# Mamba selective-scan mixer with layer norm, then a quantised feed-forward layer

A Trainium2 kernel in raw Bass, and a series of changes to it. Each change is traced through the code, then its result is given.

The mixer phase handles 16 chunks of 512 tokens that alternate between two sequences. Each chunk runs 32 steps: the scalar engine forms decays into four PSUM banks, the pool engine forms `dbu`, the vector engine scans into `h`, and the tensor engine transposes `h` so that the vector engine can add it into `yt`. Slots between these steps carry the projections, convolution and softplus of the next chunk, the `z` projection of the current one, and the output projection and layer norm of the previous one; the projections pass through two shared `G` banks. Every engine has its own instruction stream, and counting semaphores, whose values in the mixer `Chunk.count` computes per chunk, order reads and writes between and within engines. A second phase quantises the feed-forward weights and runs two matmuls, a residual add and a layer norm per chunk.

## The inputs

The reference program's inputs, by name, type and shape:

~~~text
L0_attn_hidden_states: float32 [2, 4096, 512]
L0_attn_in_proj_w: float32 [2048, 512]
L0_attn_conv_w: float32 [1024, 1, 4]
L0_attn_conv_b: float32 [1024]
L0_attn_x_proj_w: float32 [96, 1024]
L0_attn_dt_proj_w: float32 [1024, 64]
L0_attn_dt_proj_b: float32 [1024]
L0_attn_A_log: float32 [1024, 16]
L0_attn_D: float32 [1024]
L0_attn_out_proj_w: float32 [512, 1024]
L0_ffn_W1: float32 [2048, 512]
L0_ffn_b1: float32 [2048]
L0_ffn_W2: float32 [512, 2048]
L0_ffn_b2: float32 [512]
~~~

## The kernel

This version passes the check below. Parts that the changes do not touch are left out, as marked.

~~~python
from contextlib import ExitStack
import concourse.bass as bass
from concourse import mybir
F32 = mybir.dt.float32
F32R = mybir.dt.float32r
ALU = mybir.AluOpType
ACT = mybir.ActivationFunctionType
AX = mybir.AxisListType
P = 128
BATCH, SEQ, DM = 2, 4096, 512
DI, NS, KC, DTR = 1024, 16, 4, 64
DFF = 2048
TC = 512
CHUNKS = BATCH * SEQ // TC
CPB = SEQ // TC
NB = DI // P
KM = DM // P
TB = TC // P
HB = NB // 2
XD = DTR + 2 * NS
NJ = DFF // P
EPS_LN = 1e-5
EPS_Q = 1e-5
ONE_UP = 1.0 + 2.0 ** -23
STEPS = 2 * NS
class Chunk:
    def __init__(self, i, j, bases=None):
        self.i, self.j, self.par, self.bases = i, j, j % 2, bases
    def count(self, per_chunk, count):
        base = self.bases[per_chunk] if self.bases else self.i * (2 * per_chunk)
        return base + (self.j * per_chunk + count)
    def token(self):
        return self.i * TC + (self.par * SEQ + self.j // 2 * TC)
    def near(self, d):
        return Chunk(self.i, self.j + d, self.bases)
def wait(eng, sem, chunk, per_chunk, count):
    value = chunk.count(per_chunk, count)
    if not isinstance(value, int) or value > 0:
        eng.wait_ge(sem, value)
def walk(eng, body):
# ... lines 41 to 45 left out
    body(Chunk(CHUNKS // 2 - 1, 1), False, True)
KINDS = {"x": NB, "z": NB, "xd": 1, "ct": 1, "dt": NB, "y": NB, "o": TB}
CONV_STEP = 16
SLOTS = {}
for _tb in range(TB):
    for _s in range(8):
        SLOTS[_s, _tb] = [("x", _s, (_tb,))]
    for _s in range(8, 16):
        SLOTS[_s, _tb] = [("o", (_s - 8) // 2, (_s % 2 * TB + _tb,))]
SLOTS[CONV_STEP, 1] = [("z", 0, tuple(range(KM))), ("z", 1, tuple(range(KM))), ("xd", 0, tuple(range(NB)))]
SLOTS[17, 0] = [("ct", 0, ())]
DT_AT = {17: (0,), 18: (1, 2), 19: (3, 4), 20: (5, 6), 21: (7,)}
for _s, _tiles in DT_AT.items():
    for _n, _i in enumerate(_tiles):
        SLOTS.setdefault((_s, _n), []).append(("dt", _i, ()))
Z_AT = {18: 2, 20: 3, 22: 4, 24: 5, 26: 6, 27: 7}
for _s, _i in Z_AT.items():
    if _s in DT_AT:
        SLOTS[_s, 2], SLOTS[_s, 3] = [("z", _i, (0, 1))], [("z", _i, (2, 3))]
    else:
        for _tb in range(TB):
            SLOTS[_s, _tb] = [("z", _i, (_tb,))]
LN_STEP = 23
Z_SILU_STEP = STEPS - 1
SP_STEP = {19 + 2 * q: q for q in range(4)}
CONV_DONE = [(i // 2) * 2 * KC + 2 * (KC - 1) + i % 2 + 1 for i in range(NB)]
RESIDUAL_STEP = {10 + 2 * tb: tb for tb in range(TB)}
def banks():
    order = [("y", i) for i in range(NB)]
    for s in range(STEPS):
        for tb in range(TB):
            for kind, i, _ in SLOTS.get((s, tb), []):
                if (kind, i) not in order:
                    order.append((kind, i))
    return {name: n % 2 for n, name in enumerate(order)}
BANK = banks()
def mixer_phase(nc, x_tm, x_cm, w_in, conv_w, conv_b, w_xp, w_dt, b_dt, a_log, d_skip, w_out, b_rows, x1):
    ctx = ExitStack()
    with ctx:
        def sb(name, shape, dt=F32):
            return ctx.enter_context(nc.sbuf_tensor(name, shape, dt))
        def sem(name):
            return ctx.enter_context(nc.semaphore(name))
        win = sb("win", [P, 2, KM, P])
        wout = sb("wout", [P, NB, DM])
        wxp = sb("wxp", [P, NB, XD])
        wdt = sb("wdt", [DTR, DI])
        ident = sb("ident", [P, P])
        cw = sb("cw", [P, NB, KC])
        cb = sb("cb", [P, NB])
        bdt = sb("bdt", [P, NB])
        dsk = sb("dsk", [P, NB])
        aneg = sb("aneg", [P, NB, NS])
        minus1 = sb("minus1", [P, 1])
        ones = sb("ones_hb", [P, HB])
        epsln = sb("epsln", [P, 1])
        xt = sb("xt", [P, KM, TC])
        xres = sb("xres", [P, TB, DM])
        xpad = sb("xpad", [P, NB, KC - 1 + TC])
        hist = sb("hist", [P, 2, NB, KC - 1])
        x = sb("x", [P, 2, NB, TC])
        z = sb("z", [P, NB, TC])
        dt = sb("dt", [P, 2, NB, TC])
        dtx = sb("dtx", [P, NB, TC])
        yt = sb("yt", [P, TB, DI])
        bb = sb("bb", [P, 2, TC])
        dbu = sb("dbu", [P, 2, 2, TC])
        h = sb("h", [P, 2, HB, TC])
        carry = sb("carry", [P, 2, NS, NB])
        xdbl = sb("xdbl", [XD, TC])
        ct = sb("ct", [P, 2, TB, XD])
# ... lines 117 to 120 left out
        def quarter(q):
            return slice(2 * q, 2 * q + 2)
        def t2(q):
            return xpad[:, 2 * (q % 2):2 * (q % 2) + 2, KC - 1:]
        def t3(q):
            return xpad[:, HB + 2 * (q % 2):HB + 2 * (q % 2) + 2, KC - 1:]
        G = [ctx.enter_context(nc.psum_tensor(f"gemm{i}", [P, 512], F32)) for i in range(2)]
        DA = [ctx.enter_context(nc.psum_tensor(f"decay{i}", [P, TC], F32)) for i in range(4)]
        HT = [ctx.enter_context(nc.psum_tensor(f"ht{i}", [P, 512], F32)) for i in range(2)]
# ... lines 130 to 136 left out
        x1_out = sem("x1_out")
        consts_set = sem("consts_set")
        ident_zero = sem("ident_zero")
        ident_set = sem("ident_set")
# ... lines 141 to 163 left out
        scanned = sem("scanned")
        carried = sem("carried")
        ht_full = sem("ht_full")
        y_added = sem("y_added")
# ... lines 168 to 174 left out
        N_WEIGHTS = 7
        SCANS = NS * NB
        DBUS = NS * HB
        ADDS = STEPS * TB
        def wait_full(eng, kind, chunk, i):
            wait(eng, full[kind], chunk, KINDS[kind], i + 1)
        def wait_read(eng, kind, chunk, i):
            wait(eng, read[kind], chunk, KINDS[kind], i + 1)
        block = ctx.enter_context(nc.Block())
        @block.sync
        def _(sp):
            def load_xt(token, kind):
                sp.dma_start(xt[:, :, :], x_cm.rearrange("(k p) t -> p k t", p=P)[:, :, bass.ds(token, TC)])\
                    .then_inc(xt_in[kind], 16)
            def load_win(kind, i):
                block_of = i + (NB if kind == "z" else 0)
                sp.dma_start(win[:, i % 2, :, :], w_in[block_of]).then_inc(win_in[kind][i % 2], 16)
            def load_bb(c, n):
                wait(sp, dbu_ready, c, DBUS, (n - 1) * HB)
                sp.dma_start(bb[:, n % 2, :], b_rows[c.par, n:n + 1, :].to_broadcast([P, TC])).then_inc(bb_in[n % 2], 16)
            def store_b(f):
                wait_read(sp, "xd", f, 0)
                sp.dma_start(b_rows[f.par, :, :], xdbl[DTR:DTR + NS, :]).then_inc(b_out, 16)
            def store_x1(p, token):
                wait(sp, x1_ready, p, 1, 1)
                sp.dma_start(x1[bass.ds(token, TC), :].rearrange("(a p) e -> p a e", p=P), xres[:, :, :])\
                    .then_inc(x1_out, 16)
            def load_x(p, token):
                wait(sp, x1_out, p, 16, 0)
                sp.dma_start(xres[:, :, :], x_tm[bass.ds(token, TC), :].rearrange("(a p) e -> p a e", p=P))\
                    .then_inc(x_in, 16)
# ... lines 206 to 220 left out
            def chunk(c, is_first, is_last):
                p, f = c.near(-1), c.near(1)
                fixed = isinstance(c.i, int)
                tok_c, tok_f, tok_p = (t if fixed else sp.snap(t) for t in (c.token(), f.token(), p.token()))
                if not is_last:
                    if is_first:
                        wait_full(sp, "x", c, NB - 1)
                    else:
                        wait_full(sp, "z", p, NB - 1)
                    load_xt(tok_f, "x")
                    load_win("x", 0)
                    load_win("x", 1)
                wait(sp, b_out, c, 16, 16)
                load_bb(c, 0)
                load_bb(c, 1)
                if not is_first:
                    load_x(p, tok_p)
                if not is_last:
                    for i in range(2, NB):
                        wait_full(sp, "x", f, i - 2)
                        load_win("x", i)
                        if i % 2 == 0:
                            load_bb(c, i // 2 + 1)
                    wait_full(sp, "x", f, NB - 1)
                else:
                    for n in range(2, 5):
                        load_bb(c, n)
                    wait_full(sp, "z", p, NB - 1)
                load_xt(tok_c, "z")
                load_win("z", 0)
                load_win("z", 1)
                for n in range(5, 10):
                    load_bb(c, n)
                for i in (2, 3):
                    wait_full(sp, "z", c, i - 2)
                    load_win("z", i)
                if not is_last:
                    store_b(f)
                for i, n in ((4, 10), (5, 11), (6, 12), (7, 13)):
                    load_bb(c, n)
                    wait_full(sp, "z", c, i - 2)
                    load_win("z", i)
                load_bb(c, 14)
                load_bb(c, 15)
                if not is_first:
                    store_x1(p, tok_p)
            walk(sp, chunk)
            last = Chunk(CHUNKS // 2 - 1, 1)
            load_x(last, last.token())
            store_x1(last, last.token())
            wait(sp, x1_out, last, 16, 16)
        @block.gpsimd
        def _(pool):
            nc.gpsimd.memset(ones[:, :], 1.0).then_inc(consts_set, 1)
            nc.gpsimd.memset(minus1[:, :], -1.0).then_inc(consts_set, 1)
            nc.gpsimd.memset(epsln[:, :], EPS_LN).then_inc(consts_set, 1)
            nc.gpsimd.memset(ident[:, :], 0.0).then_inc(ident_zero, 1)
            pool.wait_ge(consts_set, 3)
            pool.wait_ge(ident_zero, 1)
            nc.gpsimd.affine_select(out=ident[:, :], in_=ident[:, :], compare_op=ALU.not_equal, fill=1.0,
                                    base=0, pattern=[[-1, P]], channel_multiplier=1).then_inc(ident_set, 1)
            def gate(p, i):
                if i == 0:
                    wait(pool, z_ready, p, NB, NB)
                wait_read(pool, "y", p, i)
                nc.gpsimd.tensor_tensor(x[:, p.par, i, :], x[:, p.par, i, :], z[:, i, :], ALU.mult).then_inc(gated, 1)
            def save_state(c, s):
                n, hf = s // 2, s % 2
                wait(pool, scanned, c, SCANS, (s + 1) * HB)
                last = h[:, hf, :, TC - 1]
                nc.gpsimd.tensor_tensor(carry[:, c.par, n, hf * HB:(hf + 1) * HB], last, ones[:, :], ALU.mult)\
                    .then_inc(carried, 1)
            def chunk(c, is_first, is_last):
                for s in range(STEPS):
                    n, hf = s // 2, s % 2
                    if s >= 2:
                        save_state(c, s - 2)
                    elif not is_first:
                        save_state(c.near(-1), STEPS - 2 + s)
                    if hf == 0:
                        wait(pool, bb_in[n % 2], c, NS // 2 * 16, (n // 2 + 1) * 16)
                    for q in (2 * hf, 2 * hf + 1):
                        m = n * HB + q
                        if n == 0:
                            wait(pool, dtx_ready, c, 4, q + 1)
                        wait(pool, scanned, c, SCANS, 2 * (m - 1))
                        nc.gpsimd.tensor_tensor(dbu[:, m % 2, :, :], dtx[:, quarter(q), :],
                                                bb[:, n % 2:n % 2 + 1, :].to_broadcast([P, 2, TC]),
                                                ALU.mult).then_inc(dbu_ready, 1)
                    if 1 <= s <= NB and not is_first:
                        gate(c.near(-1), s - 1)
            walk(pool, chunk)
            for i in range(NB):
                gate(Chunk(CHUNKS // 2 - 1, 1), i)
        @block.scalar
        def _(act):
            act.wait_ge(alog_in, 16)
            nc.scalar.activation(aneg[:, :, :], aneg[:, :, :], ACT.Exp).then_inc(a_exp, 1)
            act.wait_ge(weights_in, 16 * N_WEIGHTS)
            act.wait_ge(consts_set, 3)
            act.wait_ge(a_set, 1)
            def decay(c, s, j):
                n, hf = s // 2, s % 2
                k = s * HB + j
                i = hf * HB + j
                if n == 0 and j % 2 == 0:
                    wait(act, dt_ready, c, 4, i // 2 + 1)
                wait(act, scanned, c, SCANS, k - 3)
                nc.scalar.activation(DA[k % 4][:, :], dt[:, c.par, i, :], ACT.Exp, scale=aneg[:, i, n:n + 1])\
                    .then_inc(decay_ready, 1)
            def take_x(f, i):
                wait_full(act, "x", f, i)
                nc.scalar.activation(xpad[:, i, KC - 1:], G[BANK["x", i]][:, :], ACT.Copy).then_inc(read["x"], 1)
            def silu_x(f, blocks):
                for i in blocks:
                    wait(act, conv_step, f, NB * KC, CONV_DONE[i])
                    nc.scalar.activation(x[:, f.par, i, :], x[:, f.par, i, :], ACT.Silu).then_inc(x_ready, 1)
            def take_xd(f):
                wait_full(act, "xd", f, 0)
                nc.scalar.activation(xdbl[:, :], G[BANK["xd", 0]][0:XD, :], ACT.Copy).then_inc(read["xd"], 1)
            def take_ct(f):
                wait_full(act, "ct", f, 0)
                nc.scalar.activation(ct[:, f.par, :, :],
                                     G[BANK["ct", 0]][:, 0:TB * XD].rearrange("p (a e) -> p a e", e=XD),
                                     ACT.Copy).then_inc(read["ct"], 1)
            def take_dt(f, i):
                wait_full(act, "dt", f, i)
                nc.scalar.activation(dt[:, f.par, i, :], G[BANK["dt", i]][:, :], ACT.Identity, bias=bdt[:, i:i + 1])\
                    .then_inc(read["dt"], 1)
            def softplus_e(f, q):
                if q == 0:
                    wait(act, hist_saved, f, 1, 1)
                wait_read(act, "dt", f, 2 * q + 1)
                nc.scalar.activation(t2(q), dt[:, f.par, quarter(q), :], ACT.Abs).then_inc(abs_ready, 1)
                wait(act, abs_ready, f, 4, q + 1)
                nc.scalar.activation(t2(q), t2(q), ACT.Exp, scale=-1.0).then_inc(e_ready, 1)
            def softplus_ln(f, q):
                wait(act, u_ready, f, 4, q + 1)
                if q >= 2:
                    wait(act, dt_ready, f, 4, q - 1)
                nc.scalar.activation(t3(q), t2(q), ACT.Ln).then_inc(l1_ready, 1)
                wait(act, l1_ready, f, 4, q + 1)
                nc.scalar.activation(t3(q), t3(q), ACT.Ln)
                nc.scalar.activation(t2(q), t2(q), ACT.Ln, bias=minus1[:, :]).then_inc(l23_ready, 1)
            def softplus_abs(f, q):
                wait(act, s1_ready, f, 4, q + 1)
                nc.scalar.activation(t2(q), dt[:, f.par, quarter(q), :], ACT.Abs).then_inc(abs2_ready, 1)
            def softplus_exp(f, q):
                wait(act, s_ready, f, 4, q + 1)
                nc.scalar.activation(t3(q), t3(q), ACT.Exp).then_inc(log1p_ready, 1)
# ... lines 371 to 375 left out
            def silu_z(c):
                wait_read(act, "z", c, NB - 1)
                for i in range(NB):
                    nc.scalar.activation(z[:, i, :], z[:, i, :], ACT.Silu).then_inc(z_ready, 1)
# ... lines 380 to 390 left out
            for i in range(NB):
                take_dt(first, i)
            for q in range(5):
                if q < 4:
                    softplus_e(first, q)
                    softplus_ln(first, q)
                    softplus_abs(first, q)
                if q:
                    softplus_exp(first, q - 1)
            for j in range(HB):
                decay(first, 0, j)
            def chunk(c, is_first, is_last):
                p, f = c.near(-1), c.near(1)
                for s in range(STEPS):
                    for j in range(HB):
                        if s + 1 < STEPS:
                            decay(c, s + 1, j)
                        elif not is_last:
                            decay(f, 0, j)
                        if j == 1 and not is_last:
                            if s - 2 in SP_STEP:
                                softplus_abs(f, SP_STEP[s - 2])
                            if s - 1 in SP_STEP:
                                softplus_ln(f, SP_STEP[s - 1])
                        if j >= 2 and not is_last:
                            for i in DT_AT.get(s - 1, ())[j - 2:j - 1]:
                                take_dt(f, i)
                        if j == 2 and not is_last:
                            if s - 3 in SP_STEP:
                                softplus_exp(f, SP_STEP[s - 3])
                            if s in SP_STEP:
                                softplus_e(f, SP_STEP[s])
                    if s == CONV_STEP:
                        for i in range(HB):
                            if i < 2:
                                take_z(c, i)
                            if not is_last:
                                silu_x(f, (2 * i, 2 * i + 1))
                        if not is_last:
                            take_xd(f)
                    if not is_last:
                        if 1 <= s <= NB:
                            take_x(f, s - 1)
                        if s == CONV_STEP + 2:
                            take_ct(f)
                    if s - 1 in Z_AT:
                        take_z(c, Z_AT[s - 1])
                    if s == LN_STEP + 1 and not is_first:
                        norm_scale(p)
                    if s == Z_SILU_STEP:
                        silu_z(c)
# ... lines 442 to 444 left out
        def _(dve):
            dve.wait_ge(a_exp, 1)
            nc.vector.tensor_scalar(aneg[:, :, :], aneg[:, :, :], -1.0, None, ALU.mult).then_inc(a_set, 1)
            nc.vector.memset(hist[:, :, :, :], 0.0).then_inc(state_zero, 1)
            nc.vector.memset(carry[:, :, :, :], 0.0).then_inc(state_zero, 1)
            dve.wait_ge(weights_in, 16 * N_WEIGHTS)
            dve.wait_ge(state_zero, 2)
            def conv(f):
                wait(dve, hist_saved, f, 1, -1)
                nc.vector.tensor_copy(xpad[:, :, 0:KC - 1], hist[:, f.par, :, :]).then_inc(hist_put, 1)
                wait_full(dve, "o", f.near(-2), TB - 1)
                wait(dve, hist_put, f, 1, 1)
                for i in range(0, NB, 2):
                    for k in range(KC - 1, -1, -1):
                        for e in (i, i + 1):
                            if k == KC - 1:
                                wait_read(dve, "x", f, e)
                                ins = nc.vector.tensor_scalar(x[:, f.par, e, :], xpad[:, e, k:k + TC], cw[:, e, k:k + 1],
                                                              cb[:, e:e + 1], ALU.mult, ALU.add)
                            else:
                                wait(dve, conv_step, f, NB * KC, i * KC + 2 * (KC - 2 - k) + (e - i) + 1)
                                ins = nc.vector.scalar_tensor_tensor(x[:, f.par, e, :], xpad[:, e, k:k + TC],
                                                                     cw[:, e, k:k + 1], x[:, f.par, e, :],
                                                                     ALU.mult, ALU.add)
                            ins.then_inc(conv_step, 1)
                nc.vector.tensor_copy(hist[:, f.par, :, :], xpad[:, :, TC:]).then_inc(hist_saved, 1)
            def softplus_u(f, q):
                wait(dve, e_ready, f, 4, q + 1)
                nc.vector.tensor_scalar(t2(q), t2(q), 1.0, ONE_UP, ALU.add, ALU.max).then_inc(u_ready, 1)
            def softplus_ratio(f, q):
                wait(dve, l23_ready, f, 4, q + 1)
                nc.vector.tensor_tensor(t3(q), t3(q), t2(q), ALU.subtract).then_inc(s1_ready, 1)
            def softplus_s(f, q):
                wait(dve, abs2_ready, f, 4, q + 1)
                nc.vector.tensor_tensor(t3(q), t3(q), t2(q), ALU.subtract).then_inc(s_ready, 1)
            def softplus_sum(f, q):
                wait(dve, log1p_ready, f, 4, q + 1)
                nc.vector.scalar_tensor_tensor(dt[:, f.par, quarter(q), :], dt[:, f.par, quarter(q), :], 0.0, t3(q),
                                               ALU.max, ALU.add).then_inc(dt_ready, 1)
            def softplus(f, s):
                if s - 2 in SP_STEP:
                    softplus_ratio(f, SP_STEP[s - 2])
                if s - 1 in SP_STEP:
                    softplus_u(f, SP_STEP[s - 1])
                if s - 3 in SP_STEP:
                    softplus_s(f, SP_STEP[s - 3])
                if s - 4 in SP_STEP:
                    softplus_sum(f, SP_STEP[s - 4])
            def make_dtx(f, q):
                wait(dve, dt_ready, f, 4, q + 1)
                if q == 0:
                    wait(dve, x_ready, f, NB, NB)
                nc.vector.tensor_tensor(dtx[:, quarter(q), :], dt[:, f.par, quarter(q), :], x[:, f.par, quarter(q), :],
                                        ALU.mult).then_inc(dtx_ready, 1)
            def scan(c, s, j):
                n, hf = s // 2, s % 2
                if j == 0:
                    wait(dve, ht_full, c, ADDS, (s - 1) * TB)
                    wait(dve, carried, c, STEPS, s - 1)
                k = s * HB + j
                i = hf * HB + j
                wait(dve, decay_ready, c, SCANS, k + 1)
                if j % 2 == 0:
                    wait(dve, dbu_ready, c, DBUS, k // 2 + 1)
                nc.vector.tensor_tensor_scan(h[:, hf, j, :], DA[k % 4][:, :], dbu[:, k // 2 % 2, j % 2, :],
                                             carry[:, c.par, n, i:i + 1], ALU.mult, ALU.add).then_inc(scanned, 1)
            def add_to_y(c, s, tb):
                n, hf = s // 2, s % 2
                q = s * TB + tb
                wait(dve, ht_full, c, ADDS, q + 1)
                dst = yt[:, tb, hf * 512:hf * 512 + 512]
                cc = ct[:, c.par, tb, DTR + NS + n:DTR + NS + n + 1]
                if n == 0:
                    ins = nc.vector.tensor_scalar(dst, HT[q % 2][:, :], cc, None, ALU.mult)
                else:
                    wait(dve, y_added, c, ADDS, q - 2 * TB + 1)
                    ins = nc.vector.scalar_tensor_tensor(dst, HT[q % 2][:, :], cc, dst, ALU.mult, ALU.add)
                ins.then_inc(y_added, 1)
            def skip(p, i):
                wait_full(dve, "y", p, i)
                nc.vector.scalar_tensor_tensor(x[:, p.par, i, :], x[:, p.par, i, :], dsk[:, i:i + 1],
                                               G[BANK["y", i]][:, :], ALU.mult, ALU.add).then_inc(read["y"], 1)
            def residual(p, tb):
                if tb == 0:
# ... lines 529 to 541 left out
            def norm_apply(p):
                wait(dve, rstd_ready, p, 1, 1)
                for tb in range(TB):
                    ins = nc.vector.tensor_scalar(xres[:, tb, :], xres[:, tb, :], mv[:, tb, 0:1], rstd[:, tb:tb + 1],
                                                  ALU.subtract, ALU.mult)
                ins.then_inc(x1_ready, 1)
            first = Chunk(0, 0)
            conv(first)
            for q in range(5):
                if q < 4:
                    softplus_u(first, q)
                    softplus_ratio(first, q)
                    softplus_s(first, q)
                if q:
                    softplus_sum(first, q - 1)
                    make_dtx(first, q - 1)
            def chunk(c, is_first, is_last):
                p, f = c.near(-1), c.near(1)
                for s in range(STEPS):
                    for j in range(HB):
                        scan(c, s, j)
                        if s:
                            add_to_y(c, s - 1, j)
                        elif not is_first:
                            add_to_y(p, STEPS - 1, j)
                        if j == 0 and not is_last:
                            softplus(f, s)
                    if not is_first:
                        if s == 0:
                            for i in range(NB):
                                skip(p, i)
                        if s in RESIDUAL_STEP:
                            residual(p, RESIDUAL_STEP[s])
                        if s == LN_STEP:
                            norm_sums(p)
                        if s == LN_STEP + 2:
                            norm_apply(p)
                    if not is_last:
                        if s == CONV_STEP:
                            conv(f)
                        if s >= STEPS - 2:
                            for q in range(2 * (s % 2), 2 * (s % 2) + 2):
                                make_dtx(f, q)
            walk(dve, chunk)
            last = Chunk(CHUNKS // 2 - 1, 1)
            for tb in range(TB):
                add_to_y(last, STEPS - 1, tb)
            for i in range(NB):
                skip(last, i)
            for tb in range(TB):
                residual(last, tb)
            norm_sums(last)
            norm_apply(last)
        @block.tensor
        def _(pe):
            pe.wait_ge(ident_set, 1)
# ... lines 598 to 624 left out
            def dt_proj(f, i, room):
                room("dt", f, i)
                nc.tensor.matmul(G[BANK["dt", i]][:, :], wdt[:, i * P:(i + 1) * P], xdbl[0:DTR, :], start=True,
                                 stop=True).then_inc(full["dt"], 1)
# ... lines 629 to 646 left out
            def transpose_h(c, s, tb):
                q = s * TB + tb
                if tb == 0:
                    wait(pe, scanned, c, SCANS, (s + 1) * HB)
                wait(pe, y_added, c, ADDS, q - 1)
                for j in range(HB):
                    ins = nc.tensor.transpose(HT[q % 2][:, j * P:(j + 1) * P], h[:, s % 2, j, tb * P:(tb + 1) * P],
                                              ident[:, :])
                ins.then_inc(ht_full, 1)
# ... lines 656 to 674 left out
            for i in range(NB):
                dt_proj(first, i, room)
            def chunk(c, is_first, is_last):
                p, f = c.near(-1), c.near(1)
                room = prologue if is_first else rooms(last_z(p))
                def slot(s, tb):
                    for kind, i, parts in SLOTS.get((s, tb), ()):
                        if kind == "z":
                            in_proj("z", c, i, parts, room)
                        elif kind == "o":
                            if not is_first:
                                out_proj(p, i, parts, room)
                        elif not is_last:
                            if kind == "x":
                                in_proj("x", f, i, parts, room)
                            elif kind == "xd":
                                x_proj(f, parts, room)
                            elif kind == "ct":
                                transpose_xd(f, room)
                            else:
                                dt_proj(f, i, room)
                if not is_first:
                    for i in range(NB):
                        transpose_y(p, i, room)
                for s in range(STEPS):
                    for tb in range(TB):
                        transpose_h(c, s, tb)
                        slot(s, tb)
            walk(pe, chunk)
            last = Chunk(CHUNKS // 2 - 1, 1)
            room = rooms(last_z(last))
            for i in range(NB):
                transpose_y(last, i, room)
            for tb in range(TB):
                out_proj(last, tb, range(NB), room)
def ffn_phase(nc, x1, w1, b1, w2, b2, out):
    ctx = ExitStack()
    with ctx:
        def sb(name, shape, dt=F32):
            return ctx.enter_context(nc.sbuf_tensor(name, shape, dt))
        def sem(name):
            return ctx.enter_context(nc.semaphore(name))
# ... lines 717 to 720 left out
        ident = sb("ident2", [P, P])
        ones = sb("ones", [P, P])
        sums = sb("sums", [P, 2])
        thr = sb("thr", [P, 2, 2])
# ... lines 725 to 737 left out
        XT = [ctx.enter_context(nc.psum_tensor(f"xt_ps{i}", [P, TC], F32)) for i in range(2)]
        HP = [ctx.enter_context(nc.psum_tensor(f"hidden_ps{i}", [P, TC], F32)) for i in range(2)]
        OP = [ctx.enter_context(nc.psum_tensor(f"out_ps{i}", [P, DM], F32)) for i in range(TB)]
        raw_in = sem("raw_in")
        raw2_in = sem("raw2_in")
        bias_in = sem("bias_in")
        consts_set = sem("consts_set2")
        ident_zero = sem("ident_zero2")
        ident_set = sem("ident_set2")
# ... lines 747 to 770 left out
        PAIRS = CHUNKS // 2
        @block.sync
        def _(sp):
            sp.dma_start(raw[:, 0, :].rearrange("p (k f) -> p k f", k=KM), w1.rearrange("(k p) f -> p k f", p=P))\
                .then_inc(raw_in, 16)
            sp.dma_start(raw[:, 1, :].rearrange("p (j e) -> p j e", j=NJ), w2.rearrange("(j p) e -> p j e", p=P))\
                .then_inc(raw2_in, 16)
            sp.dma_start(b1c[:, :], b1).then_inc(bias_in, 16)
            sp.dma_start(b2r[:, :], b2.rearrange("(o e) -> o e", o=1).to_broadcast([P, DM])).then_inc(bias_in, 16)
            def load(first, par):
                sp.dma_start(xr[:, par, :, :], x1[bass.ds(first, TC), :].rearrange("(a p) e -> p a e", p=P))\
                    .then_inc(x_in[par], 16)
            def store(it, first, par):
                sp.wait_ge(y_ready, it + 1)
                sp.dma_start(out[bass.ds(first, TC), :].rearrange("(a p) e -> p a e", p=P), xr[:, par, :, :])\
                    .then_inc(stored[par], 16)
            load(0, 0)
            load(TC, 1)
            with sp.Fori(0, PAIRS - 1) as i:
                firsts = [sp.snap(i * (2 * TC) + par * TC) for par in range(4)]
                for par in range(2):
                    store(2 * i + par, firsts[par], par)
                    sp.wait_ge(stored[par], i * 16 + 16)
                    load(firsts[par + 2], par)
            for par in range(2):
                store(CHUNKS - 2 + par, (CHUNKS - 2 + par) * TC, par)
            for par in range(2):
                sp.wait_ge(stored[par], PAIRS * 16)
        @block.gpsimd
        def _(pool):
            nc.gpsimd.memset(epsln[:, :], EPS_LN).then_inc(consts_set, 1)
            nc.gpsimd.memset(ones[:, :], 1.0).then_inc(consts_set, 1)
            nc.gpsimd.memset(ident[:, :], 0.0).then_inc(ident_zero, 1)
            pool.wait_ge(ident_zero, 1)
            nc.gpsimd.affine_select(out=ident[:, :], in_=ident[:, :], compare_op=ALU.not_equal, fill=1.0,
                                    base=0, pattern=[[-1, P]], channel_multiplier=1).then_inc(ident_set, 1)
            pool.sem_inc(added, TB)
        def chunk_order(eng, body):
            with eng.Fori(0, PAIRS - 1) as i:
# ... lines 810 to 814 left out
        def _(act):
            act.wait_ge(bias_in, 32)
            act.wait_ge(consts_set, 2)
            def split_hi(it):
                for k in range(KM):
                    act.wait_ge(xt_full, it * KM + k + 1)
                    nc.scalar.activation(xhi[:, k, :], XT[k % 2][:, :], ACT.Copy).then_inc(hi_ready, 1)
            split_hi(0)
            def chunk(i, it, par, last):
                for j in range(NJ):
                    act.wait_ge(hp_full, it * NJ + j + 1)
                    if j >= 2:
                        act.wait_ge(hlo_ready, it * NJ + j - 1)
                    nc.scalar.activation(hr[:, j % 2, :], HP[j % 2][:, :], ACT.Relu, bias=b1c[:, j:j + 1])\
                        .then_inc(relu_done, 1)
                if not last:
                    split_hi(it + 1)
                act.wait_ge(mv_ready, it + 1)
                nc.scalar.activation(lnv[:, :], mv[:, :, 1], ACT.Ln, bias=epsln[:, :]).then_inc(lnv_ready, 1)
                act.wait_ge(lnv_ready, it + 1)
                nc.scalar.activation(rstd[:, :], lnv[:, :], ACT.Exp, scale=-0.5).then_inc(rstd_ready, 1)
            chunk_order(act, chunk)
        @block.vector
        def _(dve):
# ... lines 839 to 844 left out
            dve.wait_ge(total_ready, 1)
            nc.vector.tensor_scalar(thr[:, :, 0], XT[0][:, 0:2], 0.5 / (DFF * DM), 0.5 * EPS_Q, ALU.mult, ALU.add)\
                .then_inc(thr_step, 1)
            dve.wait_ge(thr_step, 1)
            nc.vector.tensor_scalar(thr[:, :, 1], thr[:, :, 0], -1.0, None, ALU.mult).then_inc(thr_step, 1)
            dve.wait_ge(thr_step, 2)
            for w in range(2):
                wq = (w1q if w == 0 else w2q)[:, :, :].rearrange("p a b -> p (a b)")
                for c in range(KM):
                    part = slice(c * DFF, (c + 1) * DFF)
# ... lines 855 to 867 left out
            split_lo(0)
            def chunk(i, it, par, last):
                for j in range(NJ):
                    dve.wait_ge(relu_done, it * NJ + j + 1)
                    if j >= 2:
                        dve.wait_ge(h_used, it * NJ + j - 1)
                    nc.vector.tensor_copy(hhi[:, j % 2, :], hr[:, j % 2, :]).then_inc(hhi_ready, 1)
                    dve.wait_ge(hhi_ready, it * NJ + j + 1)
                    nc.vector.tensor_tensor(hlo[:, j % 2, :], hr[:, j % 2, :], hhi[:, j % 2, :].bitcast(F32),
                                            ALU.subtract).then_inc(hlo_ready, 1)
                    if j >= 8 and j < 8 + TB:
                        tb = j - 8
                        nc.vector.tensor_tensor(xr[:, par, tb, :], xr[:, par, tb, :], b2r[:, :], ALU.add)\
                            .then_inc(res_ready, 1)
                if not last:
                    split_lo(it + 1)
                dve.wait_ge(h_used, it * NJ + NJ)
                dve.wait_ge(res_ready, it * TB + TB)
                for tb in range(TB):
                    nc.vector.tensor_tensor(xr[:, par, tb, :], OP[tb][:, :], xr[:, par, tb, :], ALU.add).then_inc(added, 1)
                for tb in range(TB):
                    dve.wait_ge(added, it * TB + TB + tb + 1)
                    nc.vector.bn_stats(stats[:, tb, :], xr[:, par, tb, :]).then_inc(stats_ready, 1)
                dve.wait_ge(stats_ready, it * TB + TB)
                dve.sem_inc(stats_seen, 1)
                for tb in range(TB):
                    ins = nc.vector.bn_aggr(mv[:, tb, :], stats[:, tb, :])
                ins.then_inc(mv_ready, 1)
                dve.wait_ge(rstd_ready, it + 1)
                for tb in range(TB):
                    ins = nc.vector.tensor_scalar(xr[:, par, tb, :], xr[:, par, tb, :], mv[:, tb, 0:1],
                                                  rstd[:, tb:tb + 1], ALU.subtract, ALU.mult)
                ins.then_inc(y_ready, 1)
            chunk_order(dve, chunk)
        @block.tensor
        def _(pe):
            pe.wait_ge(consts_set, 2)
            pe.wait_ge(sums_ready, 2)
            nc.tensor.matmul(XT[0][:, 0:2], ones[:, :], sums[:, :], start=True, stop=True).then_inc(total_ready, 1)
            pe.wait_ge(ident_set, 1)
            pe.wait_ge(quantised, 2 * KM)
            def transposes(it, par, i, blocks):
                pe.wait_ge(x_in[par], i * 16 + 16)
                for k in blocks:
                    if k >= 2:
                        pe.wait_ge(lo_ready, it * KM + k - 1)
                    for tb in range(TB):
                        ins = nc.tensor.transpose(XT[k % 2][:, tb * P:(tb + 1) * P],
                                                  xr[:, par, tb, k * P:(k + 1) * P], ident[:, :])
                    ins.then_inc(xt_full, 1)
            transposes(0, 0, 0, range(KM))
            def chunk(i, it, par, last):
                def up(j):
                    if j >= 2:
                        pe.wait_ge(relu_done, it * NJ + j - 1)
                    for k in range(KM):
                        for part in (xhi, xlo):
                            ins = nc.tensor.matmul(HP[j % 2][:, :], w1q[:, k, j * P:(j + 1) * P], part[:, k, :],
                                                   start=(k == 0 and part is xhi), stop=(k == KM - 1 and part is xlo))
                    ins.then_inc(hp_full, 1)
                def down(j):
                    pe.wait_ge(hlo_ready, it * NJ + j + 1)
                    for tb in range(TB):
                        if j == 0:
                            pe.wait_ge(added, it * TB + tb + 1)
                        for part in (hhi, hlo):
                            ins = nc.tensor.matmul(OP[tb][:, :], part[:, j % 2, tb * P:(tb + 1) * P], w2q[:, j, :],
                                                   start=(j == 0 and part is hhi), stop=(j == NJ - 1 and part is hlo))
                    ins.then_inc(h_used, 1)
                pe.wait_ge(lo_ready, it * KM + KM)
                up(0)
                for j in range(NJ):
                    if j + 1 < NJ:
                        up(j + 1)
                    if j == NJ - 2 and not last:
                        transposes(it + 1, 1 - par, i + par, range(2))
                    down(j)
                    if j == NJ - 2 and not last:
                        transposes(it + 1, 1 - par, i + par, range(2, KM))
            chunk_order(pe, chunk)
def build(nc, x_tm, x_cm, w_in, conv_w, conv_b, w_xp, w_dt, b_dt, a_log, d_skip, w_out, w1, b1, w2, b2, out):
    nc.disable_value_cache = True
    b_rows = nc.dram_tensor("b_rows", [2, NS, TC], F32, kind="Internal").ap()
    x1 = nc.dram_tensor("x1", [BATCH * SEQ, DM], F32, kind="Internal").ap()
    mixer_phase(nc, x_tm, x_cm, w_in, conv_w, conv_b, w_xp, w_dt, b_dt, a_log, d_skip, w_out, b_rows, x1)
    ffn_phase(nc, x1, w1, b1, w2, b2, out)
def kernel(L0_attn_hidden_states, L0_attn_in_proj_w, L0_attn_conv_w, L0_attn_conv_b, L0_attn_x_proj_w,
# ... lines 955 to 979 left out
    args = [nc.dram_tensor(name, a.shape, F32, kind="ExternalInput").ap() for name, a in arrays.items()]
    out = nc.dram_tensor("out", [BATCH * SEQ, DM], F32, kind="ExternalOutput").ap()
# ... lines 982 to 985 left out
~~~

## The check

Each version is built for the chip and then run in the instruction-level simulator with its race detector on. The run must end, and the outputs must be finite and agree with the reference within bounds. A version can fail by a data race (a PSUM bank conflict among them), a semaphore race, a deadlock, NaN or inf, wrong values, a read of memory that it has not written, or a refusal by the build. The simulator fills memory that was never written with NaN and refuses most reads of bytes that still belong to an earlier tile.

## Change 1, to the kernel above

~~~diff
--- before.py
+++ after.py
@@ -97,7 +97,6 @@
         dsk = sb("dsk", [P, NB])
         aneg = sb("aneg", [P, NB, NS])
         minus1 = sb("minus1", [P, 1])
-        ones = sb("ones_hb", [P, HB])
         epsln = sb("epsln", [P, 1])
         xt = sb("xt", [P, KM, TC])
         xres = sb("xres", [P, TB, DM])
@@ -271,11 +270,9 @@
             wait(sp, x1_out, last, 16, 16)
         @block.gpsimd
         def _(pool):
-            nc.gpsimd.memset(ones[:, :], 1.0).then_inc(consts_set, 1)
             nc.gpsimd.memset(minus1[:, :], -1.0).then_inc(consts_set, 1)
             nc.gpsimd.memset(epsln[:, :], EPS_LN).then_inc(consts_set, 1)
             nc.gpsimd.memset(ident[:, :], 0.0).then_inc(ident_zero, 1)
-            pool.wait_ge(consts_set, 3)
             pool.wait_ge(ident_zero, 1)
             nc.gpsimd.affine_select(out=ident[:, :], in_=ident[:, :], compare_op=ALU.not_equal, fill=1.0,
                                     base=0, pattern=[[-1, P]], channel_multiplier=1).then_inc(ident_set, 1)
@@ -287,9 +284,7 @@
             def save_state(c, s):
                 n, hf = s // 2, s % 2
                 wait(pool, scanned, c, SCANS, (s + 1) * HB)
-                last = h[:, hf, :, TC - 1]
-                nc.gpsimd.tensor_tensor(carry[:, c.par, n, hf * HB:(hf + 1) * HB], last, ones[:, :], ALU.mult)\
-                    .then_inc(carried, 1)
+                nc.gpsimd.tensor_copy(carry[:, c.par, n, hf * HB:(hf + 1) * HB], h[:, hf, :, TC - 1]).then_inc(carried, 1)
             def chunk(c, is_first, is_last):
                 for s in range(STEPS):
                     n, hf = s // 2, s % 2
@@ -317,7 +312,7 @@
             act.wait_ge(alog_in, 16)
             nc.scalar.activation(aneg[:, :, :], aneg[:, :, :], ACT.Exp).then_inc(a_exp, 1)
             act.wait_ge(weights_in, 16 * N_WEIGHTS)
-            act.wait_ge(consts_set, 3)
+            act.wait_ge(consts_set, 2)
             act.wait_ge(a_set, 1)
             def decay(c, s, j):
                 n, hf = s // 2, s % 2
~~~

The change drops the buffer `ones` and its memset, has `save_state` use `tensor_copy` in place of a multiply by ones, removes the pool engine's wait on `consts_set` and lowers the scalar engine's to 2. Two things are to be checked: whether the copy puts the same `h` columns into `carry` under the same semaphores, and whether every remaining `consts_set` wait matches the memsets that increment it.

`save_state` still waits for `scanned` at `(s + 1) * HB`, so all four scans of step `s` are done before it reads. It copies `h[:, hf, :, TC - 1]`, four fp32 values per partition, into the four columns `hf * HB:(hf + 1) * HB` of `carry`, and raises `carried` by 1 as the multiply did. A product with 1.0 is the value itself, so `carry` holds the same numbers. `scan` waits for `carried` at `s - 1`, which covers `save_state(c, s - 2)`, the pool engine's read of the `h` half that step `s` overwrites. Data and order both hold.

In the mixer phase `consts_set` is now raised by two memsets, `minus1` and `epsln`. The one printed wait left on it is `act.wait_ge(consts_set, 2)`, which is met exactly when both are set. The pool engine reads neither buffer, and `ones` was the only constant behind its dropped wait. `affine_select` reads `ident`, and `pool.wait_ge(ident_zero, 1)` still orders that. The feed-forward phase has its own semaphore `consts_set2` and its own `ones`.

Verdict: it passes the check.

Result: the version passed the check.

## Change 2, to the kernel above

~~~diff
--- before.py
+++ after.py
@@ -58,13 +58,10 @@
 for _s, _tiles in DT_AT.items():
     for _n, _i in enumerate(_tiles):
         SLOTS.setdefault((_s, _n), []).append(("dt", _i, ()))
-Z_AT = {18: 2, 20: 3, 22: 4, 24: 5, 26: 6, 27: 7}
+Z_AT = {22: 2, 23: 3, 24: 4, 25: 5, 26: 6, 28: 7}
 for _s, _i in Z_AT.items():
-    if _s in DT_AT:
-        SLOTS[_s, 2], SLOTS[_s, 3] = [("z", _i, (0, 1))], [("z", _i, (2, 3))]
-    else:
-        for _tb in range(TB):
-            SLOTS[_s, _tb] = [("z", _i, (_tb,))]
+    for _tb in range(TB):
+        SLOTS[_s, _tb] = [("z", _i, (_tb,))]
 LN_STEP = 23
 Z_SILU_STEP = STEPS - 1
 SP_STEP = {19 + 2 * q: q for q in range(4)}
@@ -408,8 +405,6 @@
                         elif not is_last:
                             decay(f, 0, j)
                         if j == 1 and not is_last:
-                            if s - 2 in SP_STEP:
-                                softplus_abs(f, SP_STEP[s - 2])
                             if s - 1 in SP_STEP:
                                 softplus_ln(f, SP_STEP[s - 1])
                         if j >= 2 and not is_last:
@@ -420,6 +415,8 @@
                                 softplus_exp(f, SP_STEP[s - 3])
                             if s in SP_STEP:
                                 softplus_e(f, SP_STEP[s])
+                        if j == 3 and s - 2 in SP_STEP and not is_last:
+                            softplus_abs(f, SP_STEP[s - 2])
                     if s == CONV_STEP:
                         for i in range(HB):
                             if i < 2:
@@ -488,8 +485,6 @@
                     softplus_u(f, SP_STEP[s - 1])
                 if s - 3 in SP_STEP:
                     softplus_s(f, SP_STEP[s - 3])
-                if s - 4 in SP_STEP:
-                    softplus_sum(f, SP_STEP[s - 4])
             def make_dtx(f, q):
                 wait(dve, dt_ready, f, 4, q + 1)
                 if q == 0:
@@ -564,7 +559,7 @@
                             add_to_y(c, s - 1, j)
                         elif not is_first:
                             add_to_y(p, STEPS - 1, j)
-                        if j == 0 and not is_last:
+                        if j == 1 and not is_last:
                             softplus(f, s)
                     if not is_first:
                         if s == 0:
@@ -579,6 +574,8 @@
                     if not is_last:
                         if s == CONV_STEP:
                             conv(f)
+                        if s - 4 in SP_STEP:
+                            softplus_sum(f, SP_STEP[s - 4])
                         if s >= STEPS - 2:
                             for q in range(2 * (s % 2), 2 * (s % 2) + 2):
                                 make_dtx(f, q)
~~~

The change moves `z` tiles 2 to 5 and 7 to later steps in `Z_AT`, one part per slot, and shifts `softplus_abs`, `softplus` and `softplus_sum` later within their steps. Two things are to be checked: whether each softplus stage is issued before any instruction that needs its result, and whether the sync engine can issue every `load_bb` before the step that must finish for its preceding `full["z"]` wait.

For a quarter whose first step is b, the scalar engine issues `softplus_e` at b, `softplus_ln` at b+1, `softplus_abs` at b+2 with `j == 3`, and `softplus_exp` at b+3 with `j == 2`. The vector engine issues `softplus_u`, `softplus_ratio` and `softplus_s` at `j == 1` of b+1, b+2 and b+3, and `softplus_sum` at the end of b+4. Each stage's producer stands earlier, so this place holds.

Row n of `bb` serves steps 2n and 2n+1. The sync engine issues `load_bb(c, 10)`, then waits for `full["z"]` of tile 2, and only after that issues `load_bb(c, 11)`. Tile 2 now sits in the slots of step 22.

At step 22 the pool engine needs `bb_in[1]` at 96, but five odd rows give 80. `scan(c, 22, 0)` needs `dbu_ready` at 45 and gets 44. Behind it stands `add_to_y(c, 21, 0)`, so `y_added` stays at 84, and `transpose_h(c, 21, 2)` needs 85. The tensor engine never reaches step 22, tile 2 never fills, and the circle closes on the sync engine.

Verdict: it deadlocks.

Result: the version deadlocked.

~~~text
DeadlockException: Deadlock detected!
simulate(): machine quiescent with 34 timeline(s) still parked — deadlock:
  core 0 I-125: parked on SemWait { wait: SyncWait { sync_type: semaphore, id: 119, ant_name: Some("z_full"), wait_mode: sem_ge_imm, wait_value: Some(3), wait_reg: None }, receive_overhead_ns: 0 }
  core 0 I-14709: parked on DeviceAcquire { device: Engine { engine: PE, component: WAIT_STAGE }, role: OTHER, parts: DeviceParts { mask: 65535, mode: 0 } }
  core 0 I-14709: parked on SemWait { wait: SyncWait { sync_type: semaphore, id: 154, ant_name: Some("y_added"), wait_mode: sem_ge_imm, wait_value: Some(85), wait_reg: None }, receive_overhead_ns: 29 }
  core 0 I-14710: parked on DeviceAcquire { device: Engine { engine: PE, component: WAIT_STAGE }, role: OTHER, parts: DeviceParts { mask: 65535, mode: 0 } }
[cut]
~~~

## Change 3, to the kernel above

~~~diff
--- before.py
+++ after.py
@@ -58,13 +58,10 @@
 for _s, _tiles in DT_AT.items():
     for _n, _i in enumerate(_tiles):
         SLOTS.setdefault((_s, _n), []).append(("dt", _i, ()))
-Z_AT = {18: 2, 20: 3, 22: 4, 24: 5, 26: 6, 27: 7}
+Z_AT = {22: 2, 23: 3, 24: 4, 25: 5, 26: 6, 28: 7}
 for _s, _i in Z_AT.items():
-    if _s in DT_AT:
-        SLOTS[_s, 2], SLOTS[_s, 3] = [("z", _i, (0, 1))], [("z", _i, (2, 3))]
-    else:
-        for _tb in range(TB):
-            SLOTS[_s, _tb] = [("z", _i, (_tb,))]
+    for _tb in range(TB):
+        SLOTS[_s, _tb] = [("z", _i, (_tb,))]
 LN_STEP = 23
 Z_SILU_STEP = STEPS - 1
 SP_STEP = {19 + 2 * q: q for q in range(4)}
@@ -256,11 +253,11 @@
                     load_win("z", i)
                 if not is_last:
                     store_b(f)
-                for i, n in ((4, 10), (5, 11), (6, 12), (7, 13)):
+                load_bb(c, 10)
+                for i, n in ((4, 11), (5, 12), (6, 13), (7, 14)):
                     load_bb(c, n)
                     wait_full(sp, "z", c, i - 2)
                     load_win("z", i)
-                load_bb(c, 14)
                 load_bb(c, 15)
                 if not is_first:
                     store_x1(p, tok_p)
@@ -408,8 +405,6 @@
                         elif not is_last:
                             decay(f, 0, j)
                         if j == 1 and not is_last:
-                            if s - 2 in SP_STEP:
-                                softplus_abs(f, SP_STEP[s - 2])
                             if s - 1 in SP_STEP:
                                 softplus_ln(f, SP_STEP[s - 1])
                         if j >= 2 and not is_last:
@@ -420,6 +415,8 @@
                                 softplus_exp(f, SP_STEP[s - 3])
                             if s in SP_STEP:
                                 softplus_e(f, SP_STEP[s])
+                        if j == 3 and s - 2 in SP_STEP and not is_last:
+                            softplus_abs(f, SP_STEP[s - 2])
                     if s == CONV_STEP:
                         for i in range(HB):
                             if i < 2:
@@ -488,8 +485,6 @@
                     softplus_u(f, SP_STEP[s - 1])
                 if s - 3 in SP_STEP:
                     softplus_s(f, SP_STEP[s - 3])
-                if s - 4 in SP_STEP:
-                    softplus_sum(f, SP_STEP[s - 4])
             def make_dtx(f, q):
                 wait(dve, dt_ready, f, 4, q + 1)
                 if q == 0:
@@ -564,7 +559,7 @@
                             add_to_y(c, s - 1, j)
                         elif not is_first:
                             add_to_y(p, STEPS - 1, j)
-                        if j == 0 and not is_last:
+                        if j == 1 and not is_last:
                             softplus(f, s)
                     if not is_first:
                         if s == 0:
@@ -579,6 +574,8 @@
                     if not is_last:
                         if s == CONV_STEP:
                             conv(f)
+                        if s - 4 in SP_STEP:
+                            softplus_sum(f, SP_STEP[s - 4])
                         if s >= STEPS - 2:
                             for q in range(2 * (s % 2), 2 * (s % 2) + 2):
                                 make_dtx(f, q)
~~~

The change moves `z` tiles 2 to 5 and 7 later in `Z_AT`, issues `load_bb` for rows 11 to 14 one `full["z"]` wait earlier, and shifts three softplus calls within their steps. Two things are to be checked: whether no `full["z"]` wait on the sync engine precedes a `bb` row which that tile's step needs, and whether the shifted softplus stages keep their order over `t2`, `t3` and `dt`.

Row n of `bb` serves steps 2n and 2n+1, and the `full["z"]` waits in the reordered part cover tiles 2, 3, 4 and 5, now at steps 22 to 25. Those steps use rows 11, 11, 12 and 12. Rows 11, 12, 13 and 14 are issued just before the four waits, so no wait precedes a row its tile needs. `load_bb(c, 14)` itself waits for `dbu_ready` at 52, the multiplies through row 12 at step 25, and `load_bb(c, 15)` for 56, through row 13 at step 27. Each of the 16 rows is loaded once.

Take a quarter starting at step b. `softplus_abs` overwrites `t2` after `s1_ready`, so the ratio has read it. `softplus_s` waits for `abs2_ready`, `softplus_exp` for `s_ready`, and `softplus_sum` for `log1p_ready`.

Quarter q+2 reuses the buffers. Its `softplus_e` at b+4 follows `softplus_exp` of q, which waited for the last `t2` reader. Its `softplus_ln` at b+5 waits for `dt_ready`, raised by the sum at the end of b+4. The last sum is at step 29, before `make_dtx` at 30 and 31.

Verdict: it passes the check.

Result: the version passed the check.
